# A change to a kernel

A Trainium2 kernel in Tile for eight cores. Each change is traced through the code before it is run; then its result is given, and at the end why.

## The inputs

From the reference program:

~~~python
kernel_name = 'mk_early_fusion_d1_tok_img1024_r4_9262cf'
~~~

The reference program's inputs, by name, type and shape, before any split over the cores:

~~~text
x: bfloat16 [32, 3, 96, 96]
txt: bfloat16 [32, 77, 256]
L0_tok_ln1_g: bfloat16 [768]
L0_tok_ln1_b: bfloat16 [768]
L0_tok_W_proj: bfloat16 [768, 256]
L0_tok_b_proj: bfloat16 [256]
L0_tok_ln2_g: bfloat16 [256]
L0_tok_ln2_b: bfloat16 [256]
L0_tok_cls_token: bfloat16 [1, 1, 256]
L0_tok_pos_emb: bfloat16 [1, 37, 256]
L0_attn_ln_gamma: bfloat16 [256]
L0_attn_ln_beta: bfloat16 [256]
L0_attn_w_qkv: bfloat16 [256, 3072]
L0_attn_w_out: bfloat16 [1024, 256]
L0_ffn_gate_w: bfloat16 [16, 256]
L0_ffn_gate_b: bfloat16 [16]
L0_ffn_We1: bfloat16 [16, 256, 128]
L0_ffn_be1: bfloat16 [16, 128]
L0_ffn_We2: bfloat16 [16, 128, 256]
L0_ffn_be2: bfloat16 [16, 256]
L0_ffn_We3: bfloat16 [16, 256, 128]
L0_ffn_be3: bfloat16 [16, 128]
L0_ffn_ws1: bfloat16 [256, 256]
L0_ffn_bs1: bfloat16 [256]
L0_ffn_ws2: bfloat16 [256, 256]
L0_ffn_bs2: bfloat16 [256]
L0_ffn_ws3: bfloat16 [256, 256]
L0_ffn_bs3: bfloat16 [256]
~~~

## The kernel

This version passes the check below.

~~~python
import numpy as np
import ml_dtypes
import concourse.bass as bass
from concourse import mybir
from concourse.libnrt import PhysicalAddress, logical_to_physical_core_id
from concourse.replica_groups import get_dma_mask_from_physical
F32 = mybir.dt.float32
BF = mybir.dt.bfloat16
ACT = mybir.ActivationFunctionType
OP = mybir.AluOpType
AX = mybir.AxisListType
NI = 4
NT = 114
D = 256
NH = 16
NE = 16
TOK = NI * NT
PADC = 472
PE = mybir.EngineType.PE
EPS = 1e-5
SHARD = ("core_a", "core_b", "hbm")
ORDER = list(range(1, 37)) + [0] + list(range(37, 114))
NP = 36
TX = 37
def input_shard_spec():
    return {"x": (SHARD, None, None, None), "txt": (SHARD, None, None)}
def _consts():
    inv = 1.0 / 10000.0 ** (np.arange(0, 64, 2, dtype=np.float64) / 64)
    p = np.maximum(np.array(ORDER) - 1, 0).astype(np.float64)
    ang = np.tile(inv[:, None] * p[None, :], (4, 1))
    ident = np.eye(128)
    sel = np.zeros((128, 128))
    sel[::32, :] = 1.0
    sel2 = np.zeros((128, 256))
    sel2[0, 0:128] = 1.0
    sel2[1, 128:256] = 1.0
    parts = [ident, sel, sel2, np.cos(ang), -np.sin(ang), np.sin(ang)]
    return np.concatenate(parts, axis=1).astype(np.float32).astype(ml_dtypes.bfloat16)
def kernel(tc, ins, outs):
    nc = tc.nc
    out = outs[0]
    T, V, S, G, SY = nc.tensor, nc.vector, nc.scalar, nc.gpsimd, nc.sync
    I = {k.replace("L0_", ""): v[:] for k, v in ins.items()}
    cst_d = nc.inline_tensor(_consts(), name="csttab")
    with tc.tile_pool(name="w", bufs=1) as wp, \
            tc.tile_pool(name="a", bufs=1) as ap_, \
            tc.tile_pool(name="wk", bufs=2) as wk, \
            tc.tile_pool(name="st", bufs=4) as st, \
            tc.psum_pool(name="ps", bufs=1) as ps:
        early = tc.psum_pool(name="pse", bufs=1)
        pse = early.__enter__()
        x_sb = wp.tile([128, 2048], BF, name="x_sb")
        xsq = wp.tile([128, 2048], BF, name="xsq")
        xg1 = wp.tile([128, 2048], BF, name="xg1")
        wpj = wp.tile([128, 16, 256], BF, name="wpj")
        gnat = wp.tile([48, 2, 48], BF, name="gnat")
        gb1 = wp.tile([128, 2, 16], BF, name="gb1")
        ones = wp.tile([128, 128], BF, name="ones")
        hb = wp.tile([NT, NI, D], BF, name="hb")
        posp = wp.tile([128, D], BF, name="posp")
        vec = wp.tile([1, 4, D], BF, name="vec")
        pick = wp.tile([1, 2, 128], BF, name="pick")
        gbr = wp.tile([1, 16], BF, name="gbr")
        cst = wp.tile([128, 512 + 3 * NT], BF, name="cst")
        wq = wp.tile([128, 2, 3072], BF, name="wq")
        wr = wp.tile([128, 2, 2, 2, 512], BF, name="wr")
        wo = wp.tile([128, 8, D], BF, name="wo")
        we1 = wp.tile([128, NE, 2, 128], BF, name="we1")
        we3 = wp.tile([128, NE, 2, 128], BF, name="we3")
        we2 = wp.tile([128, NE, D], BF, name="we2")
        ws1 = wp.tile([128, 2, D], BF, name="ws1")
        ws3 = wp.tile([128, 2, D], BF, name="ws3")
        ws2 = wp.tile([128, 2, D], BF, name="ws2")
        be2 = wp.tile([17, D], BF, name="be2")
        rgb = wp.tile([4, 128], BF, name="rgb")
        rows = wp.tile([36, 128], BF, name="rows")
        gw = wp.tile([16, D], BF, name="gw")
        ident = cst[:, 0:128]
        osel = cst[:, 128:256]
        sel2 = cst[0:2, 256:512]
        xs = I["x"]
        wsrc = I["tok_W_proj"].rearrange("(p j c) e -> c p j e", j=16, c=3)
        def load_x(eng, pr, b, c):
            p = pr * 64 + c * 16
            eng.dma_start(
                out=x_sb[p:p + 16, b * 1024:b * 1024 + 576].rearrange("p (h w) -> p h w", w=96),
                in_=xs[2 * pr + b, c].rearrange("(h p) w -> p h w", p=16))
        zero = wp.tile([128, 128], BF, name="zero")
        V.memset(zero[:], 0.0)
        V.memset(ones[:], 1.0)
        V.memset(pick[:], 0.0)
        V.memset(pick[:, 0, :].rearrange("p (b n) -> p b n", b=2)[:, :, 0:NP], 1.0)
        V.memset(pick[:, 1, :].rearrange("p (b n) -> p b n", b=2)[:, :, NP:TX], 1.0)
        V.memset(posp[:], 0.0)
        x2, q2, xg2 = [t_[:].rearrange("p (b n) -> p b n", b=2) for t_ in (x_sb, xsq, xg1)]
        V.memset(x_sb[32:64, :], 0.0)
        for t_ in (x2, q2, xg2):
            V.memset(t_[:, :, 576:], 0.0)
        V.memset(gb1[:], 0.0)
        V.memset(hb[0:37, :, :], 0.0)
        with nc.allow_non_contiguous_dma(reason="patch layout"):
            for k in range(12):
                if k not in (4, 5, 10, 11):
                    load_x(G, k // 6, k // 3 % 2, k % 3)
            SY.dma_start(out=cst[:, 0:128], in_=cst_d[:][:, 0:128])
            SY.dma_start(out=wpj[0:16], in_=wsrc[0])
            for i, k in enumerate(("tok_ln1_g", "tok_ln1_b")):
                S.dma_start(out=gnat[32:48, i, :], in_=I[k].rearrange("(p q) -> p q", p=16))
            SY.dma_start(out=wpj[16:32], in_=wsrc[1])
            S.dma_start(out=wpj[32:48], in_=wsrc[2])
            for k in (10, 11, 4, 5):
                load_x(S if k % 2 else SY, k // 6, k // 3 % 2, k % 3)
            SY.dma_start(out=hb[37:114, :, :], in_=I["txt"].rearrange("b t d -> t b d"))
            S.dma_start(out=cst[:, 128:], in_=cst_d[:][:, 128:])
            for i, k in enumerate(("attn_ln_gamma", "attn_ln_beta")):
                S.dma_start(out=rgb[2 * i:2 * i + 2], in_=I[k].rearrange("(a b) -> a b", a=2))
        for i, k in enumerate(("tok_b_proj", "tok_ln2_g", "tok_ln2_b")):
            SY.dma_start(out=vec[:, i, :], in_=I[k].unsqueeze(0))
        SY.dma_start(out=vec[:, 3, :], in_=I["tok_cls_token"].rearrange("a b d -> (a b) d"))
        for p0 in (0, 64):
            SY.dma_start(out=posp[p0:p0 + NP], in_=I["tok_pos_emb"][0, 1:37])
            SY.dma_start(out=posp[p0 + NP:p0 + TX], in_=I["tok_pos_emb"][0, 0:1])
        qsrc = I["attn_w_qkv"].rearrange("(t p) n -> p t n", p=128)
        for o in range(3):
            SY.dma_start(out=wq[:, :, o * 1024:(o + 1) * 1024], in_=qsrc[:, :, o * 1024:(o + 1) * 1024])
        SY.dma_start(out=wo[:], in_=I["attn_w_out"].rearrange("(t p) n -> p t n", p=128))
        SY.dma_start(out=gw[:], in_=I["ffn_gate_w"])
        SY.dma_start(out=gbr[:], in_=I["ffn_gate_b"].unsqueeze(0))
        r0 = 0
        for k, n in (("ffn_bs1", 2), ("ffn_bs3", 2)):
            SY.dma_start(out=rows[r0:r0 + n], in_=I[k].rearrange("(a b) -> a b", a=n))
            r0 += n
        for k in ("ffn_be1", "ffn_be3"):
            SY.dma_start(out=rows[r0:r0 + 16], in_=I[k])
            r0 += 16
        SY.dma_start(out=be2[0:16], in_=I["ffn_be2"])
        SY.dma_start(out=be2[16:17], in_=I["ffn_bs2"].unsqueeze(0))
        for t_, k in ((ws1, "ffn_ws1"), (ws3, "ffn_ws3"), (ws2, "ffn_ws2")):
            SY.dma_start(out=t_[:], in_=I[k].rearrange("(t p) n -> p t n", p=128))
        for q4 in range(2):
            e0, e1 = q4 * 8, q4 * 8 + 8
            SY.dma_start(out=we1[:, e0:e1], in_=I["ffn_We1"][e0:e1].rearrange("e (t p) i -> p e t i", p=128))
            SY.dma_start(out=we3[:, e0:e1], in_=I["ffn_We3"][e0:e1].rearrange("e (t p) i -> p e t i", p=128))
            SY.dma_start(out=we2[:, e0:e1], in_=I["ffn_We2"][e0:e1].rearrange("e p d -> p e d"))
        def bank(shape, dt=F32, tag="mm", bufs=3):
            return (pse if tag[0] == "S" else ps).tile(shape, dt, name=tag, tag=tag, bufs=bufs)
        def sbank(shape):
            return bank(shape, tag="S", bufs=1)
        mhalf = wp.tile([128, 4], F32, name="mhalf")
        V.memset(mhalf[:], -0.5)
        def stats(srcs, n, scale, eps, nm, behind=None):
            k = len(srcs)
            bs = st.tile([128, 4, 6], F32, name="bs_" + nm, bufs=2)
            mv = st.tile([128, 4, 2], F32, name="mv_" + nm, bufs=2)
            for i, s_ in enumerate(srcs):
                V.bn_stats(bs[0:n, i], s_)
            for i in range(k):
                V.bn_aggr(mv[0:n, i], bs[0:n, i])
            r = st.tile([128, 4], F32, name="rs_" + nm, bufs=2)
            V.tensor_scalar(r[0:n, 0:k], mv[0:n, 0:k, 1], scale, eps, OP.mult, OP.add)
            pw = G.tensor_tensor(r[0:n, 0:k], r[0:n, 0:k], mhalf[0:n, 0:k], OP.pow)
            if nm == "f":
                pows.append(pw)
            if behind is not None:
                after(pw, behind, "the patches come first")
            return mv, r
        warm = wp.tile([128, 1], F32, name="warm")
        S.activation(warm[:], mhalf[:, 0:1], ACT.Exp)
        h = ap_.tile([NT, NI, D], F32, name="h")
        xT = ap_.tile([128, 2, NI, 128], BF, name="xT")
        def attn_in(src, n, lo):
            mv, r = stats([src[0:n, im, :] for im in range(NI)], n, 1.0 + EPS, EPS * EPS, "a", xsum)
            pt = bank([128, 2, NI, 128], BF)
            xns = wk.tile([NT, NI, D], BF, name="xn", bufs=1)
            for im in range(NI):
                xn = xns[:, im]
                V.tensor_scalar(xn[0:n], src[0:n, im, :], mv[0:n, im, 0:1], r[0:n, im:im + 1],
                                OP.subtract, OP.mult)
                for t in range(2):
                    T.transpose(pt[:, t, im, 0:n], xn[0:n, t * 128:(t + 1) * 128], ident[0:n, 0:n])
            for t in range(2):
                S.activation(xT[:, t, :, lo:n], pt[:, t, :, lo:n], ACT.Identity,
                             bias=cols[:, 2 + t:3 + t], scale=cols[:, t:t + 1])
        def after(i, j, why):
            tc.add_manual_dep(i.ins, j.ins.name, mybir.DependencyInfo(
                mybir.DependencyClass.NoSync, mybir.DependencyReason.DATA), reason=why)
        order = tc.manual_schedule(engines={PE})
        order.__enter__()
        pmt = bank([128, 1024], BF, tag="pm", bufs=1)
        def hold(n):
            for _ in range(n):
                T.transpose(pmt[:, 512:640], zero[:], zero[:])
        hold(20)
        for p0 in (0, 64):
            pn = bank([128, 2, 16])
            for c in range(3):
                T.matmul(pn[p0:p0 + 48], ident[32:48, 32 - 16 * c:80 - 16 * c], gnat[32:48, :, c::3],
                         start=(c == 0), stop=(c == 2))
            V.tensor_copy(gb1[p0:p0 + 48], pn[p0:p0 + 48])
        hold(16)
        cps = [V.tensor_copy(wpj[64:112, 8 * n:8 * n + 8, :], wpj[0:48, 8 * n:8 * n + 8, :]) for n in range(2)]
        gx = gb1[0:112, 0, :].unsqueeze(1).to_broadcast([112, 36, 16])
        xr = wp.tile([128, 2, 2, 64], F32, name="xr")
        onesf = wp.tile([128, 1], F32, name="onesf")
        G.memset(xr[:], 0.0)
        G.memset(onesf[:], 1.0)
        hold(12)
        def by_patch(t_):
            return t_[0:112, :, 0:576].rearrange("p b (n j) -> p b n j", j=16)
        for b in range(2):
            after(V.tensor_tensor(by_patch(xg2)[:, b], by_patch(x2)[:, b], gx, OP.mult), cps[1], "the weights come first")
        S.activation(q2[0:112, :, 0:576], x2[0:112, :, 0:576], ACT.Square)
        V.tensor_reduce(xr[0:112, 1, :, 0:36], by_patch(q2), AX.X, OP.add)
        xp = wp.tile([128, 2, 36, 15], F32, name="xp")
        lo, n = 0, 8
        src = by_patch(x2)
        while n:
            dst = xp[0:112, :, :, lo:lo + n] if n > 1 else xr[0:112, 0, :, 0:36].unsqueeze(3)
            xsum = G.tensor_tensor(dst, src[:, :, :, 0:n], src[:, :, :, n:2 * n], OP.add)
            src, lo, n = dst, lo + n, n // 2
        bwh = wp.tile([2, 4, 256], BF, name="bwh")
        pBs = [bank([2, 256]), bank([2, 256])]
        for j in range(8):
            for k in range(2):
                p = slice(64 * k, 64 * k + 48)
                T.matmul(pBs[k][:], gb1[p, :, 8 * k + j], wpj[p, 8 * k + j, :], start=(j == 0), stop=(j == 7))
        for k in range(2):
            S.copy(bwh[:, 2 * k], pBs[k][:])
            V.tensor_tensor(bwh[:, 2 * k + 1], pBs[k][:], bwh[:, 2 * k], OP.subtract)
        S01, S23 = [bank([128, 2, 512], tag="S%d" % i, bufs=1) for i in range(2)]
        for j in range(16):
            for pr in range(2):
                T.matmul(S01[:, pr, 0:256], xg1[64 * pr:64 * pr + 48, j::16], wpj[64 * pr:64 * pr + 48, j, :],
                         start=(j == 0), stop=(j == 15))
        bgB = wp.tile([128, 2, 256], F32, name="bgB")
        G1B = wp.tile([128, 256], F32, name="G1B")
        posb = wp.tile([128, 256], F32, name="posb")
        bWB, g2B = bgB[:, 0], bgB[:, 1]
        T.matmul(S23[:, 0, 256:512], pick[:, 0, :], vec[:, 1], start=True, stop=True)
        T.matmul(S23[:, 1, 0:256], pick[:, 0, :], vec[:, 2], start=True, stop=False)
        T.matmul(S23[:, 1, 0:256], pick[:, 1, :], vec[:, 3], start=False, stop=True)
        for w_ in range(4):
            T.matmul(S23[:, 1, 256:512], sel2[:, 0:128], bwh[:, w_], start=(w_ == 0), stop=(w_ == 3))
        S.copy(G1B[:], S23[:, 1, 256:512])
        sqs = [bank([128, 2]), bank([128, 2])]
        for w_ in (1, 0):
            for pr in range(2):
                p = slice(64 * pr, 64 * pr + 48)
                T.matmul(sqs[pr][:, w_:w_ + 1], xr[p, w_].rearrange("p b n -> p (b n)"), onesf[p],
                         start=(w_ == 1), stop=True, skip_group_check=True)
        for w_ in range(4):
            T.matmul(S23[:, 0, 0:256], sel2[:, 128:256], bwh[:, w_], start=(w_ == 0), stop=False)
        T.matmul(S23[:, 0, 0:256], ones[0:1, :], vec[:, 0], start=False, stop=True)
        S.copy(bgB[:].rearrange("p a d -> p (a d)"), S23[:, 0, :])
        pc = bank([128, 4], BF)
        T.transpose(pc[:], rgb[:], ident[0:4, 0:4])
        cols = wp.tile([128, 4], F32, name="cols")
        S.copy(cols[:], pc[:])
        z = wp.tile([128, 2, 256], F32, name="z")
        with tc.high_priority():
            attn_in(hb, NT, 37)
            nmu = st.tile([128, 2], F32, name="nmu")
            for pr in range(2):
                V.tensor_scalar(nmu[:, pr:pr + 1], sqs[pr][:, 0:1], -1.0 / 768, None, OP.mult)
            mu2 = st.tile([128, 2], F32, name="mu2")
            V.tensor_tensor(mu2[:], nmu[:], nmu[:], OP.mult)
            r1 = st.tile([128, 2], F32, name="r1")
            for pr in range(2):
                V.scalar_tensor_tensor(r1[:, pr:pr + 1], sqs[pr][:, 1:2], 1.0 / 768, mu2[:, pr:pr + 1],
                                       OP.mult, OP.subtract)
            var = V.tensor_scalar(r1[:], r1[:], 0.0, EPS, OP.max, OP.add)
            G.tensor_tensor(r1[:], r1[:], mhalf[:, 0:2], OP.pow)
            for pr in range(2):
                after(V.scalar_tensor_tensor(z[:, pr], G1B[:], nmu[:, pr:pr + 1], S01[:, pr, 0:256], OP.mult, OP.add),
                      var, "Pool waits for it")
            after(V.tensor_tensor(posb[:], S23[:, 1, 0:256], posp[:], OP.add), var, "Pool waits for it")
            for pr in range(2):
                V.scalar_tensor_tensor(z[:, pr], z[:, pr], r1[:, pr:pr + 1], bWB, OP.mult, OP.add)
            mv, r2 = stats([z[:, 0], z[:, 1]], 128, 1.0, EPS, "t")
            for pr in range(2):
                V.scalar_tensor_tensor(z[:, pr], z[:, pr], mv[:, pr, 0:1], g2B, OP.subtract, OP.mult)
            for pr in range(2):
                V.scalar_tensor_tensor(z[:, pr], z[:, pr], r2[:, pr:pr + 1], posb[:], OP.mult, OP.add)
        def patch_in():
            mv, r = stats([z[:, 0], z[:, 1]], 128, 1.0 + EPS, EPS * EPS, "p")
            pt = bank([128, 2, 2, 128], BF)
            xn = wp.tile([128, 2, D], BF, name="xnz")
            for pr in range(2):
                V.tensor_scalar(xn[:, pr], z[:, pr], mv[:, pr, 0:1], r[:, pr:pr + 1], OP.subtract, OP.mult)
                for t in range(2):
                    T.transpose(pt[:, t, pr, :], xn[:, pr, t * 128:(t + 1) * 128], ident)
            for t in range(2):
                S.activation(xT[:, t].rearrange("p (r b) n -> p r b n", b=2)[:, :, :, 0:TX],
                             pt[:, t].rearrange("p r (b n) -> p r b n", b=2)[:, :, :, 0:TX], ACT.Identity,
                             bias=cols[:, 2 + t:3 + t], scale=cols[:, t:t + 1])
        def patch_h(exp):
            after(S.copy(h[:], hb[:]), exp, "attention first")
            after(S.copy(h[0:TX, 0::2], z[0:TX]), exp, "attention first")
            after(S.copy(h[0:TX, 1::2], z[64:64 + TX]), exp, "attention first")
        for o in range(2):
            for t in range(2):
                (V.tensor_copy if t else S.copy)(
                    wr[:, o, t].rearrange("p a (h d) -> p a h d", d=32),
                    wq[:, t, o * 1024:(o + 1) * 1024].rearrange("p (h a d) -> p a h d", a=2, d=32))
        vb = ap_.tile([NT, NI, NH, 65], BF, name="vb")
        G.memset(vb[:, :, :, 64:65], 1.0)
        mneg = ap_.tile([NT, NI, 128], BF, name="mneg")
        OT = ap_.tile([128, 8, NI, 128], BF, name="OT")
        cosb = cst[:, 512:512 + NT]
        sinb = cst[:, 512 + NT:512 + 3 * NT].rearrange("p (a t) -> p a t", a=2)
        G.memset(xT[:, :, :, NT:], 0.0)
        G.memset(mneg[:], 0.0)
        G.memset(OT[:, :, :, NT:], 0.0)
        def padded(nm, shape, n):
            ts = [ap_.tile(shape, BF, name="%s%d" % (nm, i)) for i in range(n)]
            for t_ in ts:
                G.memset(t_[:, :, :, NT:], 0.0)
            return ts
        RQ = padded("RQ", [128, 2, NI, 128], 4)
        RK = padded("RK", [128, 2, NI, 128], 4)
        PTs = padded("PT", [NT, 2, NI, 128], 2)
        mTs = [ap_.tile([128, TOK], BF, name="mT%d" % i) for i in range(2)]
        us2 = ap_.tile([128, 2 * PADC], BF, name="us2")
        spent = wpj[:].rearrange("p a b -> p (a b)")
        XN = 2 * NI * (NT - TX)
        def rope(X, R, lo, hi, pool, eng=V):
            n = hi - lo
            cb = cosb[:, lo:hi].unsqueeze(1).unsqueeze(1).to_broadcast([128, 2, NI, n])
            sb_ = sinb[:, :, lo:hi].unsqueeze(2).to_broadcast([128, 2, NI, n])
            t2 = wk.tile([128, 2, NI, n], BF, name="t2_%d" % lo)
            (G if pool else V).tensor_tensor(t2[:], X[:, ::-1], sb_, OP.mult)
            t1 = wk.tile([128, 2, NI, n], BF, name="t1_%d" % lo)
            eng.tensor_tensor(t1[:], X[:], cb, OP.mult)
            eng.tensor_tensor(R[:, :, :, lo:hi], t1[:], t2[:], OP.add)
        def proj_text(g, o):
            n = NT - TX
            k = (2 * g + o) % 6
            X = spent[:, k * XN:(k + 1) * XN].rearrange("p (a i t) -> p a i t", a=2, i=NI)
            for ab in range(2):
                pq = bank([128, NI, n])
                for t in range(2):
                    T.matmul(pq[:], wr[:, o, t, ab, g * 128:(g + 1) * 128], xT[:, t, :, TX:NT],
                             start=(t == 0), stop=(t == 1))
                S.copy(X[:, ab], pq[:])
            rope(X, (RQ, RK)[o][g], TX, NT, g > 0, G if g else V)
        def proj_patch(g, o):
            X = wk.tile([128, 2, NI, TX], BF, name="Xp")
            pq = bank([128, 2, NI, TX])
            for ab in range(2):
                for t in range(2):
                    T.matmul(pq[:, ab], wr[:, o, t, ab, g * 128:(g + 1) * 128], xT[:, t, :, 0:TX],
                             start=(t == 0), stop=(t == 1))
            S.copy(X[:], pq[:])
            rope(X, (RQ, RK)[o][g], 0, TX, False)
        def vproj(im, hf):
            pv = bank([128, 512])
            for t in range(2):
                T.matmul(pv[:], xT[:, t, im, :],
                         wq[:, t, 2048 + hf * 512:2048 + (hf + 1) * 512], start=(t == 0), stop=(t == 1))
            S.copy(vb[:, im, hf * 8:hf * 8 + 8, 0:64], pv[0:NT].rearrange("p (h d) -> p h d", d=64))
        def scores(u, stat, mov, first):
            for im in range(NI):
                for ab in range(2):
                    for k in range(2):
                        hh = 2 * (u % 2) + k
                        rg = slice(32 * hh, 32 * hh + 32)
                        T.matmul(scs[u % 2][:, k, im * NT:(im + 1) * NT], stat[rg, ab, im, :], mov[rg, ab, im, 0:NT],
                                 start=(first and im == 0 and ab == 0), stop=(ab == 1),
                                 skip_group_check=True)
        def sreg(u):
            return scs[u % 2][0:NT, :, 0:TOK].rearrange("p h (i t) -> p h i t", t=NT)
        def att_a(u):
            g, c0 = u // 2, 64 * (u % 2)
            scores(u, RQ[g], RK[g], True)
            V.tensor_reduce(
                mneg[:, :, c0:c0 + 64].rearrange("p i (h c) -> p h i c", c=32)[:, :, :, 0],
                sreg(u), AX.X, OP.max, negate=True)
        def att_m(u):
            p0 = 64 * (u % 2)
            for im in range(NI):
                T.transpose(pmt[p0:p0 + 64, im * NT:(im + 1) * NT], mneg[:, im, p0:p0 + 64], ident[0:NT, 0:NT])
            mT = mTs[u % 2]
            V.tensor_copy(mT[p0:p0 + 64, :], pmt[p0:p0 + 64, 0:TOK])
        exps = []
        def att_b(u):
            g = u // 2
            for k in range(2):
                hh = 2 * (u % 2) + k
                rg = slice(32 * hh, 32 * hh + 32)
                T.matmul(scs[u % 2][:, k, 0:TOK], osel[rg, :], mTs[u % 2][rg, :], start=True, stop=False,
                         skip_group_check=True)
            scores(u, RK[g], RQ[g], False)
            exps.append(S.activation(PTs[u % 2][:, :, :, 0:NT], sreg(u), ACT.Exp, scale=0.125))
        def att_av(u):
            PT = PTs[u % 2]
            Ot = wk.tile([NT, NI, 2, 64], BF, name="Ot")
            for q in range(2):
                po = bank([128, 2, 2, 65])
                for i in range(2):
                    for k in range(2):
                        T.matmul(po[:, i, k, :], PT[:, k, 2 * q + i, :], vb[:, 2 * q + i, 2 * u + k, :],
                                 start=True, stop=True)
                rc = st.tile([NT, 2, 2], F32, name="rc")
                V.reciprocal(rc[:], po[0:NT, :, :, 64])
                V.tensor_tensor(Ot[:, 2 * q:2 * q + 2], po[0:NT, :, :, 0:64],
                                rc[:].unsqueeze(3).to_broadcast([NT, 2, 2, 64]), OP.mult)
            return Ot
        def att_o(u, Ot):
            pT = pmt[:, 512:512 + TOK].rearrange("p (i t) -> p i t", t=NT)
            for im in range(NI):
                T.transpose(pT[:, im, :], Ot[:, im].rearrange("p h d -> p (h d)"), ident[0:NT, 0:NT])
            S.copy(OT[:, u, :, 0:NT], pT)
        def att_av_pair(u, q):
            PT = PTs[u % 2]
            Ot = wk.tile([NT, 2, 2, 64], BF, name="Oq")
            po = bank([128, 2, 2, 65])
            for i in range(2):
                for k in range(2):
                    T.matmul(po[:, i, k, :], PT[:, k, 2 * q + i, :], vb[:, 2 * q + i, 2 * u + k, :],
                             start=True, stop=True)
            rc = st.tile([NT, 2, 2], F32, name="rc")
            V.reciprocal(rc[:], po[0:NT, :, :, 64])
            V.tensor_tensor(Ot[:], po[0:NT, :, :, 0:64], rc[:].unsqueeze(3).to_broadcast([NT, 2, 2, 64]), OP.mult)
            return Ot
        def att_o_pair(u, q, Ot):
            pT = bank([128, 2, NT], BF)
            for i in range(2):
                T.transpose(pT[:, i, :], Ot[:, i].rearrange("p h d -> p (h d)"), ident[0:NT, 0:NT])
            S.copy(OT[:, u, 2 * q:2 * q + 2, 0:NT], pT[:])
        xx = ap_.tile([128, 2, NI, NT], BF, name="xx")
        xg = ap_.tile([128, 2, 2, 2, 2, NT], BF, name="xg")
        nr4 = ap_.tile([NT, NI], F32, name="nr4")
        cT = ap_.tile([17, NI, 128], BF, name="cT")
        G.memset(cT[:, :, NT:], 0.0)
        cB = ap_.tile([128, NE, TOK], BF, name="cB")
        cd = nc.dram_tensor("cd", [16, TOK], BF)
        everys = [ap_.tile([128, 8, n, D], BF, name="every%d" % i) for i, n in enumerate((2, 1, 1))]
        def setup_gate():
            pr_ = bank([128, 36], BF)
            T.transpose(pr_[:], rows[:], ident[0:36, 0:36])
            fc = wp.tile([128, 36], F32, name="fc")
            S.copy(fc[:], pr_[:])
            pg = bank([128, 2, 16], BF)
            for t in range(2):
                T.transpose(pg[:, t, :], gw[:, t * 128:(t + 1) * 128], ident[0:16, 0:16])
            gwT = wp.tile([128, 2, 16], BF, name="gwT")
            S.copy(gwT[:], pg[:])
            pgb = bank([NT, 16])
            T.matmul(pgb[:], ones[0:1, 0:NT], gbr[:], start=True, stop=True)
            gb = wp.tile([NT, 16], F32, name="gb")
            S.copy(gb[:], pgb[:])
            pgs = bank([NT, 16])
            for t in range(2):
                T.matmul(pgs[:], ones[:, 0:NT], gwT[:, t], start=(t == 0), stop=(t == 1))
            gsum = wp.tile([NT, 16], F32, name="gsum")
            S.copy(gsum[:], pgs[:])
            return fc, gwT, gb, gsum
        def outproj(pr, kts):
            for q in range(2):
                for kt in kts:
                    T.matmul(pas[pr][:, q * D:(q + 1) * D], OT[:, kt, 2 * pr + q, :], wo[:, kt, :],
                             start=(kt == 0 and q == 0), stop=(kt == 7), skip_group_check=True)
            if kts[-1] == 7:
                V.tensor_tensor(h[:, 2 * pr:2 * pr + 2, :], h[:, 2 * pr:2 * pr + 2, :],
                                pas[pr][0:NT].rearrange("p (i d) -> p i d", d=D), OP.add)
        lg = wk.tile([NT, NI, 16], F32, name="lg", bufs=1)
        mus = {}
        pows = []
        base_e = ap_.tile([NT, NI * 16], F32, name="base_e")
        G.memset(base_e[:], float(np.e))
        def gate_in(pr):
            hp = h[:, 2 * pr:2 * pr + 2, :]
            hs = wk.tile([NT, 2, 2, D], BF, name="hs")
            S.copy(hs[:, 0], hp)
            after(G.tensor_tensor(hs[:, 1], hp, hs[:, 0], OP.subtract), pows[pr], "the experts come first")
            pt = bank([128, 2, 2, 2, NT], BF)
            for w_ in range(2):
                for q in range(2):
                    for t in range(2):
                        T.transpose(pt[:, w_, t, q, :], hs[:, w_, q, t * 128:(t + 1) * 128], ident[0:NT, 0:NT])
            V.tensor_copy(xg[:, pr], pt[:])
        def ffn_hi(pr):
            ims = (2 * pr, 2 * pr + 1)
            mv, r = stats([h[:, im, :] for im in ims], NT, 1.0, EPS, "f")
            nr = nr4[:, 2 * pr:2 * pr + 2]
            xh = wk.tile([NT, 2, D], BF, name="xh")
            nb = st.tile([NT, 1], F32, name="nb")
            qa = 1 - pr
            V.scalar_tensor_tensor(nb[:], mv[0:NT, qa, 0:1], -1.0, r[0:NT, qa:qa + 1], OP.mult, OP.mult)
            for q, im in enumerate(ims):
                if q == qa:
                    S.activation(xh[:, q], h[:, im, :], ACT.Identity, bias=nb[:], scale=r[0:NT, q:q + 1])
                else:
                    V.tensor_scalar(xh[:, q], h[:, im, :], mv[0:NT, q, 0:1], r[0:NT, q:q + 1], OP.subtract, OP.mult)
            V.tensor_scalar(nr, r[0:NT, 0:2], -1.0, None, OP.mult)
            mus[pr] = mv
            return xh
        def ffn_tr(pr, xh):
            pt = bank([128, 2, 2, NT], BF)
            for q in range(2):
                for t in range(2):
                    T.transpose(pt[:, t, q, :], xh[:, q, t * 128:(t + 1) * 128], ident[0:NT, 0:NT])
            (V.tensor_copy if pr else S.copy)(xx[:, :, 2 * pr:2 * pr + 2, :], pt[:])
        def logits():
            pl = bank([128, NI, 16])
            for im in range(NI):
                for n in range(4):
                    T.matmul(pl[0:NT, im], xg[:, im // 2, n // 2, n % 2, im % 2, :], gwT[:, n % 2, :],
                             start=(n == 0), stop=(n == 3))
            return pl
        def gate(pl):
            def bc16(t_):
                return t_[:].unsqueeze(2).to_broadcast([NT, NI, 16])
            def tile(shape, nm, dt=F32):
                return wk.tile(shape, dt, name="g_" + nm, bufs=1)
            for im in range(NI):
                V.scalar_tensor_tensor(lg[:, im], gsum[:], mus[im // 2][0:NT, im % 2, 0:1], pl[0:NT, im],
                                       OP.mult, OP.subtract)
            V.tensor_tensor(lg[:], lg[:], bc16(nr4), OP.mult)
            mx = tile([NT, NI], "mx")
            V.tensor_reduce(mx[:], lg[:], AX.X, OP.max)
            V.tensor_tensor(lg[:], lg[:], bc16(mx), OP.subtract)
            ex = tile([NT, NI, 16], "ex")
            G.tensor_tensor(ex[:], base_e[:].rearrange("p (i e) -> p i e", e=16), lg[:], OP.pow)
            sm = tile([NT, NI], "sm")
            V.tensor_reduce(sm[:], ex[:], AX.X, OP.add)
            V.reciprocal(sm[:], sm[:])
            V.tensor_tensor(ex[:], ex[:], bc16(sm), OP.mult)
            sb = tile([NT, NI, 16], "sb")
            V.tensor_tensor(sb[:], ex[:], gb[:].unsqueeze(1).to_broadcast([NT, NI, 16]), OP.add)
            s2 = sb[:].rearrange("p i (q two) -> p (i q) two", two=2)
            psum_ = tile([NT, 32], "psum")
            pmax_ = tile([NT, 32], "pmax")
            V.tensor_tensor(psum_[:], s2[:, :, 0], s2[:, :, 1], OP.add)
            V.tensor_tensor(pmax_[:], s2[:, :, 0], s2[:, :, 1], OP.max)
            a2 = psum_[:].rearrange("p (q two) -> p q two", two=2)
            b2 = pmax_[:].rearrange("p (q two) -> p q two", two=2)
            gs = tile([NT, 16], "gs")
            gt = tile([NT, 16], "gt")
            V.tensor_tensor(gs[:], a2[:, :, 0], a2[:, :, 1], OP.max)
            V.tensor_tensor(gt[:], b2[:, :, 0], b2[:, :, 1], OP.add)
            V.tensor_tensor(gs[:], gs[:], gt[:], OP.max)
            g2 = gs[:].rearrange("p (q two) -> p q two", two=2)
            hi = tile([NT, 8], "hi")
            lo = tile([NT, 8], "lo")
            V.tensor_tensor(hi[:], g2[:, :, 0], g2[:, :, 1], OP.max)
            V.tensor_tensor(lo[:], g2[:, :, 0], g2[:, :, 1], OP.min)
            hi2 = hi[:].rearrange("p (i two) -> p i two", two=2)
            lo2 = lo[:].rearrange("p (i two) -> p i two", two=2)
            th = tile([NT, NI], "th")
            tl = tile([NT, NI], "tl")
            V.tensor_tensor(th[:], hi2[:, :, 0], hi2[:, :, 1], OP.min)
            V.tensor_tensor(tl[:], lo2[:, :, 0], lo2[:, :, 1], OP.max)
            V.tensor_tensor(th[:], th[:], tl[:], OP.max)
            drop = tile([NT, NI, 4], "drop")
            V.tensor_tensor(drop[:], gs[:].rearrange("p (i q) -> p i q", q=4),
                            th[:].unsqueeze(2).to_broadcast([NT, NI, 4]), OP.is_lt)
            V.tensor_scalar(drop[:], drop[:], -1e30, None, OP.mult)
            sv = sb[:].rearrange("p i (q f) -> p (i q) f", f=4)
            V.tensor_tensor(sv, sv, drop[:].rearrange("p i q -> p (i q)").unsqueeze(2).to_broadcast([NT, 16, 4]),
                            OP.add)
            cw = tile([NT, NI, 17], "cw", BF)
            V.memset(cw[:], 1.0)
            for q in range(NI):
                t8 = st.tile([NT, 8], F32, name="t8")
                V.max(t8[:], sb[:, q, :])
                V.scalar_tensor_tensor(cw[:, q, 0:16], sb[:, q, :], t8[:, 1:2], ex[:, q, :], OP.is_ge, OP.mult)
            return cw
        def gate_out(cw):
            pc4 = bank([17, NI, NT], BF)
            for q in range(NI):
                T.transpose(pc4[:, q, :], cw[:, q, :], ident[0:NT, 0:NT])
            V.tensor_copy(cT[:, :, 0:NT], pc4[:])
            SY.dma_start(out=cd[:].rearrange("e (i t) -> e i t", t=NT), in_=cT[0:16, :, 0:NT])
            for q4 in range(4):
                SY.dma_start(out=cB[:, q4 * 4:q4 * 4 + 4, :],
                             in_=cd[:][q4 * 4:q4 * 4 + 4, :].unsqueeze(0).to_broadcast([128, 4, TOK]))
        ffn_units = [(None, i) for i in range(2)] + [(e, 0) for e in range(NE)]
        us = [us2[:, k * PADC:(k + 1) * PADC] for k in range(2)]
        for reg, cnt in ((spent, 8), (x_sb[:], 4), (xsq[:], 4)):
            us += [reg[:, k * PADC:(k + 1) * PADC] for k in range(cnt)]
        pads = [(us2[:], 2), (spent, 8), (x_sb[:], 4), (xsq[:], 4)]
        def clear_pads():
            for reg, cnt in pads:
                after(G.memset(reg[:, 0:cnt * PADC].rearrange("p (k n) -> p k n", n=PADC)[:, :, TOK:], 0.0),
                      xsum, "the patches come first")
        def ffn_f(n):
            e, i = ffn_units[n]
            f = [fbs[(2 * n + w_) % len(fbs)] for w_ in range(2)]
            for w_, (ws, we) in enumerate(((ws1, we1), (ws3, we3))):
                for t in range(2):
                    w = ws[:, t, i * 128:(i + 1) * 128] if e is None else we[:, e, t, :]
                    T.matmul(f[w_][:, 0:TOK].rearrange("p (i t) -> p i t", t=NT), w, xx[:, t],
                             start=(t == 0), stop=(t == 1))
            bb1 = fc[:, i:1 + i] if e is None else fc[:, 4 + e:5 + e]
            bb3 = fc[:, 2 + i:3 + i] if e is None else fc[:, 20 + e:21 + e]
            s1 = wk.tile([128, TOK], BF, name="s1")
            S.activation(s1[:], f[0][:, 0:TOK], ACT.Silu, bias=bb1)
            V.scalar_tensor_tensor(us[n][:, 0:TOK], f[1][:, 0:TOK], bb3, s1[:], OP.add, OP.mult)
        def ffn_c(n):
            V.tensor_tensor(us[n][:, 0:TOK], us[n][:, 0:TOK], cB[:, n - 2, :], OP.mult)
        chunks = ((0, 1), (2,), (3,))
        def ffn_y(k, n, stop=False):
            e, i = ffn_units[n]
            w2 = ws2[:, i, :] if e is None else we2[:, e, :]
            for q, im in enumerate(chunks[k]):
                T.matmul(ys[k][:, q], us[n][:, im * NT:im * NT + 128], w2, start=(n == 0 and q == 0), stop=stop,
                         skip_group_check=True)
        def ffn_b(k):
            for q, im in enumerate(chunks[k]):
                T.matmul(ys[k][:, q], cT[:, im, :], be2[:], start=False, stop=False, skip_group_check=True)
        def add_h(k):
            n, im = len(chunks[k]), chunks[k][0]
            V.tensor_tensor(everys[k][0:NT, 0], h[:, im:im + n, :], ys[k][0:NT, 0:n], OP.add)
        def finish():
            ov = out.rearrange("(r four) t d -> four t r d", four=4)
            with tc.collective(replica_groups=[list(range(8))], shared_outs=[e[:, 1:] for e in everys], sems=len(chunks)) as cc:
                for arm in tc.SwitchCoreId([mybir.EngineType.Pool, mybir.EngineType.SP, mybir.EngineType.Activation]):
                    me = arm.logical % 8
                    if me:
                        to = logical_to_physical_core_id(arm.logical - me, arm.node_id_4)
                        pa = PhysicalAddress.from_phys(to, node_id=arm.node_id_4)
                        for k in range(len(chunks)):
                            cc.remote_dma(everys[k][0:NT, me].rearrange("p i d -> p (i d)"),
                                          everys[k][0:NT, 0].rearrange("p i d -> p (i d)"),
                                          remote_sem=cc.sems[k], pid=pa.pnc, routing_id=pa.rid,
                                          dma_engine_mask=get_dma_mask_from_physical(arm.pa.phys, to))
                        continue
                    cc.wait_entry_barrier(synchronizes=[e[:, 1:] for e in everys])
                    total = 0
                    for r in range(1, 8):
                        src = logical_to_physical_core_id(arm.logical + r, arm.node_id_4)
                        total += bin(get_dma_mask_from_physical(src, arm.pa.phys)).count("1")
                    for k, ims in enumerate(chunks):
                        ev = everys[k]
                        cc.wait_inc(cc.sems[k], total, acquire=[ev[:, 1:]])
                        for q, im in enumerate(ims):
                            SY.dma_start(out=ov[im, 37:114], in_=ev[37:114, :, q])
                            SY.dma_start(out=ov[im, 1:37], in_=ev[0:36, :, q])
                            (G if im == 3 else S).dma_start(out=ov[im, 0:1], in_=ev[36:37, :, q])
        for g in range(3):
            for o in range(2):
                proj_text(g, o)
        fc, gwT, gb, gsum = setup_gate()
        with tc.high_priority():
            patch_in()
        proj_text(3, 0)
        scs = [bank([128, 2, 512], tag="S%d" % i, bufs=1) for i in range(2)]
        proj_patch(0, 0)
        proj_patch(0, 1)
        vproj(0, 0)
        vproj(1, 0)
        att_a(0)
        proj_patch(1, 0)
        att_a(1)
        proj_patch(1, 1)
        Ots = {}
        box = {}
        fill = {-1: "t31", 0: "v20 v30", 1: "p20 p21", 2: "v01 p30", 3: "v11 p31", 4: "v21", 5: "v31"}
        def run(u):
            for w_ in fill.get(u, "").split():
                {"p": proj_patch, "t": proj_text, "v": vproj}[w_[0]](int(w_[1]), int(w_[2]))
        att_m(0)
        run(-1)
        for u in range(8):
            att_b(u)
            run(u)
            if u == 5:
                patch_h(exps[u])
                pas = [bank([128, 512])]
            if u >= 5:
                outproj(0, [[0, 1], [2, 3], [4]][u - 5])
            if u + 1 < 8:
                att_m(u + 1)
            if u > 0:
                Ots[u - 1] = att_av(u - 1)
            if u > 1:
                att_o(u - 2, Ots.pop(u - 2))
            if u + 2 < 8:
                att_a(u + 2)
        pas += [bank([128, 2, 512], tag="S0", bufs=1)[:, 0, :]]
        fpool = tc.psum_pool(name="psf", bufs=1, reuse_waits="tile")
        outproj(1, [0, 1])
        Oq = [att_av_pair(7, q) for q in range(2)]
        att_o(6, Ots[6])
        S.activation(warm[:], mhalf[:, 0:1], ACT.Silu)
        outproj(1, [2, 3, 4])
        outproj(0, [5, 6])
        att_o_pair(7, 0, Oq[0])
        outproj(1, [5])
        outproj(0, [7])
        att_o_pair(7, 1, Oq[1])
        outproj(1, [6, 7])
        early.__exit__(None, None, None)
        psf = fpool.__enter__()
        fbs = [psf.tile([128, 512], F32, name="F%d" % k) for k in range(4)] + [bank([128, 512], tag="pm", bufs=1)]
        clear_pads()
        xhs = [ffn_hi(0), ffn_hi(1)]
        ffn_tr(0, xhs[0])
        gate_in(0)
        ffn_tr(1, xhs[1])
        ys = []
        GT = 7
        for n in range(18):
            ffn_f(n)
            if n == 0:
                gate_in(1)
            if n == 1:
                pl = logits()
                with tc.high_priority():
                    cw = gate(pl)
            if n == 5:
                ys += [bank([128, 2, D]) for _ in range(2)]
                for i in range(2):
                    ffn_y(0, i)
                    ffn_y(1, i)
            if n == GT:
                gate_out(cw)
            if n == 12:
                ys.append(bank([128, 2, D]))
                for i in range(2):
                    ffn_y(2, i)
        ffn_b(0)
        for n in range(2, 18):
            ffn_c(n)
            ffn_y(0, n, n == 17)
        add_h(0)
        for k in (1, 2):
            ffn_b(k)
            for n in range(2, 18):
                ffn_y(k, n, n == 17)
            add_h(k)
        fpool.__exit__(None, None, None)
        order.__exit__(None, None, None)
        finish()
~~~

## The check

Each version is built for the chip and then run in the instruction-level simulator with its race detector on. The run must end, and the outputs must be finite and agree with the reference within bounds. A version can fail by a data race, a semaphore race, a deadlock, NaN or inf, wrong values, a read of memory that it has not written, or a refusal by the build. The simulator fills memory that was never written with NaN and refuses most reads of bytes that still belong to an earlier tile. Tile gives a tile its slot at its first write; tiles of one tag take their slots in the order in which the code first writes them, while other ready work may be reordered; a deadlock over slots is found when the kernel is built.

## Change 1, to the kernel above

~~~diff
--- before.py
+++ after.py
@@ -148,6 +148,9 @@
             return bank(shape, tag="S", bufs=1)
         mhalf = wp.tile([128, 4], F32, name="mhalf")
         V.memset(mhalf[:], -0.5)
+        one2 = wp.tile([128, 2], F32, name="one2")
+        V.memset(one2[:, 0:1], 1.0)
+        V.memset(one2[:, 1:2], -1.0)
         def stats(srcs, n, scale, eps, nm, behind=None):
             k = len(srcs)
             bs = st.tile([128, 4, 6], F32, name="bs_" + nm, bufs=2)
@@ -293,10 +296,18 @@
                 S.activation(xT[:, t].rearrange("p (r b) n -> p r b n", b=2)[:, :, :, 0:TX],
                              pt[:, t].rearrange("p r (b n) -> p r b n", b=2)[:, :, :, 0:TX], ACT.Identity,
                              bias=cols[:, 2 + t:3 + t], scale=cols[:, t:t + 1])
+        zz = wp.tile([128, 2, 2, D], BF, name="zz")
         def patch_h(exp):
-            after(S.copy(h[:], hb[:]), exp, "attention first")
-            after(S.copy(h[0:TX, 0::2], z[0:TX]), exp, "attention first")
-            after(S.copy(h[0:TX, 1::2], z[64:64 + TX]), exp, "attention first")
+            after(S.copy(zz[:, 0], z[:]), exp, "attention first")
+            after(G.tensor_tensor(zz[:, 1], z[:], zz[:, 0], OP.subtract), xsum, "the patches come first")
+        def residual(pr):
+            T.matmul(pas[pr][:], ident[0:NT, :], hb[:, 2 * pr:2 * pr + 2, :].rearrange("p i d -> p (i d)"),
+                     start=False, stop=False, skip_group_check=True)
+            for q in range(2):
+                p = slice(64 * q, 64 * q + TX)
+                for w_ in range(2):
+                    T.matmul(pas[pr][0:64, q * D:(q + 1) * D], ident[p, 64 * q:64 * q + 64], zz[p, w_, pr],
+                             start=False, stop=False, skip_group_check=True)
         for o in range(2):
             for t in range(2):
                 (V.tensor_copy if t else S.copy)(
@@ -460,18 +471,16 @@
                 for kt in kts:
                     T.matmul(pas[pr][:, q * D:(q + 1) * D], OT[:, kt, 2 * pr + q, :], wo[:, kt, :],
                              start=(kt == 0 and q == 0), stop=(kt == 7), skip_group_check=True)
-            if kts[-1] == 7:
-                V.tensor_tensor(h[:, 2 * pr:2 * pr + 2, :], h[:, 2 * pr:2 * pr + 2, :],
-                                pas[pr][0:NT].rearrange("p (i d) -> p i d", d=D), OP.add)
         lg = wk.tile([NT, NI, 16], F32, name="lg", bufs=1)
         mus = {}
         pows = []
-        base_e = ap_.tile([NT, NI * 16], F32, name="base_e")
-        G.memset(base_e[:], float(np.e))
+        def hsrc(pr):
+            return pas[pr][0:NT].rearrange("p (i d) -> p i d", d=D)
         def gate_in(pr):
             hp = h[:, 2 * pr:2 * pr + 2, :]
+            S.copy(hp, hsrc(pr))
             hs = wk.tile([NT, 2, 2, D], BF, name="hs")
-            S.copy(hs[:, 0], hp)
+            S.copy(hs[:, 0], hsrc(pr))
             after(G.tensor_tensor(hs[:, 1], hp, hs[:, 0], OP.subtract), pows[pr], "the experts come first")
             pt = bank([128, 2, 2, 2, NT], BF)
             for w_ in range(2):
@@ -481,7 +490,8 @@
             V.tensor_copy(xg[:, pr], pt[:])
         def ffn_hi(pr):
             ims = (2 * pr, 2 * pr + 1)
-            mv, r = stats([h[:, im, :] for im in ims], NT, 1.0, EPS, "f")
+            hq = hsrc(pr)
+            mv, r = stats([hq[:, q, :] for q in range(2)], NT, 1.0, EPS, "f")
             nr = nr4[:, 2 * pr:2 * pr + 2]
             xh = wk.tile([NT, 2, D], BF, name="xh")
             nb = st.tile([NT, 1], F32, name="nb")
@@ -489,9 +499,9 @@
             V.scalar_tensor_tensor(nb[:], mv[0:NT, qa, 0:1], -1.0, r[0:NT, qa:qa + 1], OP.mult, OP.mult)
             for q, im in enumerate(ims):
                 if q == qa:
-                    S.activation(xh[:, q], h[:, im, :], ACT.Identity, bias=nb[:], scale=r[0:NT, q:q + 1])
+                    S.activation(xh[:, q], hq[:, q], ACT.Identity, bias=nb[:], scale=r[0:NT, q:q + 1])
                 else:
-                    V.tensor_scalar(xh[:, q], h[:, im, :], mv[0:NT, q, 0:1], r[0:NT, q:q + 1], OP.subtract, OP.mult)
+                    V.tensor_scalar(xh[:, q], hq[:, q], mv[0:NT, q, 0:1], r[0:NT, q:q + 1], OP.subtract, OP.mult)
             V.tensor_scalar(nr, r[0:NT, 0:2], -1.0, None, OP.mult)
             mus[pr] = mv
             return xh
@@ -521,7 +531,11 @@
             V.tensor_reduce(mx[:], lg[:], AX.X, OP.max)
             V.tensor_tensor(lg[:], lg[:], bc16(mx), OP.subtract)
             ex = tile([NT, NI, 16], "ex")
-            G.tensor_tensor(ex[:], base_e[:].rearrange("p (i e) -> p i e", e=16), lg[:], OP.pow)
+            en = tile([NT, NI, 16], "en")
+            S.activation(en[:], lg[:], ACT.Silu, bias=one2[0:NT, 0:1], scale=-1.0)
+            S.activation(ex[:], lg[:], ACT.Silu, bias=one2[0:NT, 1:2])
+            V.reciprocal(en[:], en[:])
+            V.tensor_tensor(ex[:], ex[:], en[:], OP.mult)
             sm = tile([NT, NI], "sm")
             V.tensor_reduce(sm[:], ex[:], AX.X, OP.add)
             V.reciprocal(sm[:], sm[:])
@@ -670,6 +684,8 @@
                 pas = [bank([128, 512])]
             if u >= 5:
                 outproj(0, [[0, 1], [2, 3], [4]][u - 5])
+            if u == 7:
+                residual(0)
             if u + 1 < 8:
                 att_m(u + 1)
             if u > 0:
@@ -681,19 +697,23 @@
         pas += [bank([128, 2, 512], tag="S0", bufs=1)[:, 0, :]]
         fpool = tc.psum_pool(name="psf", bufs=1, reuse_waits="tile")
         outproj(1, [0, 1])
+        residual(1)
         Oq = [att_av_pair(7, q) for q in range(2)]
         att_o(6, Ots[6])
-        S.activation(warm[:], mhalf[:, 0:1], ACT.Silu)
+        after(S.activation(warm[:], mhalf[:, 0:1], ACT.Silu), exps[7], "one activation table switch")
         outproj(1, [2, 3, 4])
-        outproj(0, [5, 6])
+        outproj(0, [5])
+        outproj(1, [5])
         att_o_pair(7, 0, Oq[0])
-        outproj(1, [5])
+        outproj(0, [6])
+        outproj(1, [6])
+        att_o_pair(7, 1, Oq[1])
         outproj(0, [7])
-        att_o_pair(7, 1, Oq[1])
-        outproj(1, [6, 7])
+        outproj(1, [7])
         early.__exit__(None, None, None)
         psf = fpool.__enter__()
         fbs = [psf.tile([128, 512], F32, name="F%d" % k) for k in range(4)] + [bank([128, 512], tag="pm", bufs=1)]
+        fbs = fbs[1:] + fbs[:1]
         clear_pads()
         xhs = [ffn_hi(0), ffn_hi(1)]
         ffn_tr(0, xhs[0])
~~~

### Trace

1. The hunks in order:
 - `one2` [128,2] F32 is added in `wp`, with columns 1.0 and -1.0.
 - `zz` [128,2,2,256] BF is added. `patch_h` fills it with a high part on S and a low part on G, and no longer writes `h`.
 - `residual(pr)` adds five matmuls per pair into bank `pas[pr]`.
 - `outproj` loses the Vector add into `h`. `base_e` goes and `hsrc` comes.
 - `gate_in` copies `pas[pr]` to `h` and `hs`. `ffn_hi` reads `pas[pr]`.
 - The gate's exponential becomes two Silu activations, a reciprocal and a product, with a new tile `en`.
 - `residual(0)` is called at u=7, and `residual(1)` after `outproj(1, [0, 1])`.
 - The Silu warm-up gets a dependency on `exps[7]`. The tail of `outproj` is reordered.
 - `fbs` is rotated by one.

2. SBUF space, per partition, with tiles rounded to 32 bytes.
 - `wp` held 96,928 and gains 32 + 2,048, making 99,008.
 - `ap_`, with `base_e` gone, is 85,408. Its largest parts are `everys` 16,384, RQ and RK 16,384, `cB` 14,592, `vb` 8,320 and `OT` 8,192.
 - `wk`, with `en` at 256, is 23,584. `st` is 2,048.
 - The total is 210,048 against about 208 KiB (about 212,800), so it fits with about 2,800 bytes to spare.

3. Does the gate still compute a softmax? After subtraction of the maximum, lg ≤ 0.
 - `en` = silu(1-lg) = (1-lg)·σ(1-lg), which is at least silu(1) ≈ 0.73. The reciprocal is therefore safe.
 - `ex` = silu(lg-1) = (lg-1)·σ(lg-1). The quotient is -σ(lg-1)/σ(1-lg) = -e^(lg-1).
 - The sum is negative with magnitude at least 0.37. Its reciprocal removes both the sign and the factor 1/e.
 - The bias is a [114,1] F32 column of `one2`, written by two memsets over all 128 partitions. `base_e` has no other printed user.

4. Is `h` still fully written before its readers? `S.copy(hp, hsrc(pr))` writes all 114 partitions of images 2pr and 2pr+1. Both `gate_in` calls run, at pr=0 before the loop and pr=1 at n=0. G's subtraction and `add_h` read the same tile afterwards. Closed.

5. Does the residual index the right data? The old code put `z[0:TX]` in images 0,2 and `z[64:64+TX]` in images 1,3.
 - pr=0, q=0: p=0:37, stationary `ident[0:37, 0:64]`, moving `zz[0:37, w_, 0]`, output rows 0..63, columns 0:256. Rows 37..63 receive zeros.
 - pr=0, q=1: p=64:101, stationary `ident[64:101, 64:128]`, columns 256:512, so row 64+i goes to row i.
 - pr=1, q=1: the same rows of `zz[..., 1]`, image 3. This matches.
 - Text: `ident[0:114, :]` by `hb` [114, 512] gives 128×512, one bank. `hb` rows 0..36 are zero.
 The high and low bf16 parts keep z's precision. All of `z` is written before the copy. G reads and writes SBUF only.

6. Accumulation flags: `start=(kt == 0 and q == 0)` clears the bank's bits once, with `outproj(pr, [0, 1])` coming first in both cases. By `residual(0)` at u=7 both halves are written, so `start=False` adds. kt=7 comes last for each pair: `outproj(0, [7])`, `outproj(1, [7])`. Each kt 0..7 occurs once: pair 0 has 0,1 / 2,3 / 4 / 5 / 6 / 7, and pair 1 has 0,1 / 2,3,4 / 5 / 6 / 7. The sums are right if each addition lands.

7. Can the new matmuls run at once on the PE in one bank?
 - For q=0 the operands start at partition 0 with K=37, which occupies 32-row strips 0 and 1. For q=1 they start at partition 64, strips 2 and 3.
 - Both write `pas[pr][0:64, ...]`: the same bank, quadrants 0 and 1, in different columns.
 - The run is (q0,w0), (q0,w1), (q1,w0), (q1,w1). Between the second and third, the row groups are disjoint and the output tile has the same column position.
 - The Trainium skill's TensorE page says that LDWEIGHTS for another row group is pulled ahead and such matmuls overlap, starting about 4 ns apart. At N=256 each streams for over 100 ns, so they overlap.
 - The skill's PSUM page says that different row tiles may not access one bank at the same time, that software must prevent it, and that disjoint columns of one bank and quadrant still collide.

8. Does anything order q0 and q1? Both are TensorE instructions. `manual_schedule(engines={PE})` fixes queue order only. Their inputs `zz` and `ident` are ready together. No full-height matmul lies between them, and `skip_group_check=True` adds no wait. Tile's own ordering between two TensorE writes is queue order, which does not suffice across row tiles.

9. Do other printed sites put two row tiles in one bank? `pBs[k]`, `sqs[pr]`, `S01[:, pr]` and `scs[u % 2][:, k]` each keep one row position per bank. `ffn_b` (K=17) shares `ys` with K=128 matmuls, but their rows overlap. `residual` is thus the only place, in both pairs.

10. `pas[1]` is a view of the S0 tile in `early`, and `ffn_hi(1)` and `gate_in(1)` now read it after `early.__exit__`. Can F0 overwrite it?
 - The rotated list is F1, F2, F3, pm, F0. n=0 uses F1,F2; n=1 uses F3,pm; n=2 uses F0,F1.
 - `logits` at n=1 reads `xg[:, 1]`, which follows the transposes of `hs`, which follow both S copies from `pas[1]`. `ffn_tr(1)` similarly follows the reads in `ffn_hi(1)`.
 - PE order puts F0's first write after these, so if F0 takes S0's first bank the data is safe. The address choice, and the builder's treatment of a read past the exit, are not in the printed lines.

11. Could S0's longer life deadlock? If F1 waits for the whole S0 tile, its release needs `gate_in(1)`'s copies. Those depend on `pas[1]` and not on ffn_f(0), and S is not under manual order. In tag "mm", `pas[0]` holds one of three slots until `gate_in(0)`; `ffn_tr(0)` and `gate_in(0)` use the other two. No cycle appears.

12. Engine neighbours: S and V both read `pas[pr]`. Tile serializes two engines on the same bank within a tensor. Each Vector instruction there has one PSUM tensor input. The Silu warm-up follows `exps[7]`, already in the list.

13. Weighing: the gate, indices, flags and space hold. The read past the pool's exit is ordered by data but rests on unseen builder behaviour. The strongest fault is step 7: two row tiles writing one bank with nothing but queue order, met first in `residual(0)` at u=7. The forecast is a PSUM bank conflict, with the remaining doubt being whether the race detector models overlapping row tiles.

Verdict before the run: it fails with a data race (chance of passing: 40 in 100).

### Result

The version failed with a data race.

~~~text
concourse.bass_interp.WorkerRaceCondition: Worker process crashed during simulation: 1 (exit code 1), 2 (exit code 1), 3 (exit code 1), 4 (exit code 1), 5 (exit code 1), 6 (exit code 1), 7 (exit code 1), 8 (exit code 1)
Worker 1 raised bass_rust.PsumBankConflict: PSUM bank conflict (core 0): PE WRITE(mm_1093) and the earlier PE WRITE(mm_1093) both use PSUM bank 2, partitions 0-31, and nothing orders them: the earlier instruction is PE instruction #1200 and engine PE is only synchronized with PE instructions through #1154. PSUM collision: two Tensor Engine matmuls from different row tiles (stationary operands at SBUF partitions 0 and 64, tiling mode 64x64) write the same PSUM bank quadrant (partitions 0-63 and 0-63) without ordering. The PE array runs different row tiles of one tiling mode concurrently; on trn [cut]
Prior Instruction I-1215 :  PE Matmult wait:S[Pool_88]>=48 out=[dt.float32@mm_1093_set:[[512, 64], [1, 256]]] in=[dt.bfloat16@zz_429_set+512:[[1024, 37], [1, 256]], dt.bfloat16@cst_124_set:[[854, 37], [1, 64]]] start_tensor_calc=False stop_tensor_calc=False tile_size=(64, 64) tile_position=(0, 0) ldweights=False  layer=timed_kernel
Current Instruction I-1216 :  PE Matmult out=[dt.float32@mm_1093_set+256:[[512, 64], [1, 256]]] in=[dt.bfloat16@zz_429_set+65536:[[1024, 37], [1, 256]], dt.bfloat16@cst_124_set+54720:[[854, 37], [1, 64]]] start_tensor_calc=False stop_tensor_calc=False tile_size=(64, 64) tile_position=(64, 0) ldweights=False  layer=timed_kernel
Prior Instruction Traceback:
File "kernel.py", line 688, in kernel
residual(0)
File "kernel.py", line 309, in residual
T.matmul(pas[pr][0:64, q * D:(q + 1) * D], ident[p, 64 * q:64 * q + 64], zz[p, w_, pr],
~~~

## Trying a fix

Step 7 found this: I-1215 and I-1216 are `residual(0)`'s q=0 and q=1 matmuls, 64x64 row tiles at SBUF partitions 0 and 64, both writing `mm_1093`, bank 2. Queue order is insufficient. Both halves, for both pairs, need one shared row position. The message is cut after "on trn".

~~~diff
--- before.py
+++ after.py
@@ -305,7 +305,6 @@
                      start=False, stop=False, skip_group_check=True)
             for q in range(2):
-                p = slice(64 * q, 64 * q + TX)
                 for w_ in range(2):
-                    T.matmul(pas[pr][0:64, q * D:(q + 1) * D], ident[p, 64 * q:64 * q + 64], zz[p, w_, pr],
+                    T.matmul(pas[pr][0:64, q * D:(q + 1) * D], ident[:, 64 * q:64 * q + 64], zz[:, w_, pr],
                              start=False, stop=False, skip_group_check=True)
         for o in range(2):
~~~

With K=128 every residual matmul occupies all row strips, so no disjoint row tiles remain. `ident[:, 64 * q:64 * q + 64]` still selects the right rows. Added rows 37..63 and 101..127 of `z` are zero: `g2B` is zero there through `pick`, and `posb` through `pick` and `posp`. No tile or instruction is added. The main risk is a hidden second fault: `pas[1]` is read after `early.__exit__`, though the build accepted that. Chance of passing: 77 in 100.

The patched version passed the check.

The run confirms that no row-tile conflict is left in either `residual` call and that the build and simulator accept the read of `pas[1]`; the patched version was not run on a chip. The patch cures the fault: every `residual` matmul now spans all row strips. It gives up the overlap of the `q` halves and now relies on rows 37..63 and 101..127 of `z` being zero. The code shows no further place to mend.

## Why change 1 failed

The deciding rule is in the Trainium skill's PSUM page: different row tiles must not write one bank quadrant at once, and TensorE queue order does not prevent it. Before the change `pas[pr]` took only the K=128 matmuls of `outproj`, all in one row tile, and the residual was added on Vector.

A chip would be harmed: the PSUM page measured error 1004 for such writes at 4 or more fp32 columns, and here there are 256. This kernel was not run on one.

The trace in hindsight. The forecast was right, and by the real cause. Steps 7 and 8 decided it, and both hold; they name the pair (q0,w1), (q1,w0) that the message prints. Recounted: the sum 210,048 with about 2,800 spare, the `fbs` order F1,F2 / F3,pm / F0,F1, the kt lists, and 256 columns streaming for about 107 ns.

The doubt of step 13, whether the detector models row tiles, is settled: it does. Step 10 rested on unseen builder behaviour for the read of `pas[1]` after `early.__exit__`. The patched version keeps those lines and passes, as it does for the slots in step 11 and the gate in step 3. That settles the build and the simulator only. The failing run stopped before `residual(1)`; the patched version ran it in its mended form.

To carry over. When a change adds small-K matmuls that write one PSUM bank, accumulating or not, compare the operands' start partitions and tiling modes: different row tiles of one tiling mode with overlapping output quadrants need a wait or an explicit drain between them, separate banks, or operands whose row strips overlap (a shared row tile or a full-height one), even in disjoint columns on one queue.
